# A change to a kernel

A Trainium2 kernel in raw Bass. Each change is traced through the code before it is run; then its result is given, and at the end why.

## The inputs

The reference program's inputs, by name, type and shape:

~~~text
x: float32 [2, 2048, 512]
ctx_1024: float32 [2, 128, 512]
L0_attn_Wq: float32 [512, 512]
L0_attn_bq: float32 [512]
L0_attn_Wk: float32 [512, 512]
L0_attn_bk: float32 [512]
L0_attn_Wv: float32 [512, 512]
L0_attn_bv: float32 [512]
L0_attn_Wbeta: float32 [16, 512]
L0_attn_bbeta: float32 [16]
L0_attn_Wo: float32 [512, 512]
L0_attn_bo: float32 [512]
L0_attn_wq_conv: float32 [512, 4]
L0_attn_bq_conv: float32 [512]
L0_attn_wk_conv: float32 [512, 4]
L0_attn_bk_conv: float32 [512]
L0_attn_wv_conv: float32 [512, 4]
L0_attn_bv_conv: float32 [512]
L0_attn_norm_w: float32 [32]
L0_xattn_Wq: float32 [512, 1024]
L0_xattn_Wk: float32 [512, 1024]
L0_xattn_Wv: float32 [512, 1024]
L0_xattn_Wo: float32 [1024, 512]
L0_ffn_clip_x: float32 [1]
L0_ffn_clip_down: float32 [1]
L0_ffn_w_gate: float32 [1408, 512]
L0_ffn_w_up: float32 [1408, 512]
L0_ffn_w_down: float32 [512, 1408]
L1_attn_time_decay: float32 [512]
L1_attn_time_first: float32 [512]
L1_attn_time_mix_k: float32 [1, 1, 512]
L1_attn_time_mix_v: float32 [1, 1, 512]
L1_attn_time_mix_r: float32 [1, 1, 512]
L1_attn_W_k: float32 [512, 512]
L1_attn_W_v: float32 [512, 512]
L1_attn_W_r: float32 [512, 512]
L1_attn_W_o: float32 [512, 512]
L1_xattn_Wq: float32 [512, 512]
L1_xattn_bq: float32 [512]
L1_xattn_Wk: float32 [512, 512]
L1_xattn_bk: float32 [512]
L1_xattn_Wv: float32 [512, 512]
L1_xattn_bv: float32 [512]
L1_xattn_Wo: float32 [512, 512]
L1_xattn_bo: float32 [512]
L1_ffn_Wq: float32 [512, 512]
L1_ffn_routers: float32 [255, 512]
L1_ffn_leaf_keys: float32 [256, 512]
L1_ffn_leaf_values: float32 [256, 512]
L1_ffn_Wout_w: float32 [512, 512]
L1_ffn_Wout_b: float32 [512]
~~~

## The kernel

This version passes the check below. Parts that the changes do not touch are left out, as marked.

~~~python
import itertools
import math
from contextlib import ExitStack
import concourse.bass as bass
from concourse import mybir
P = 128
F32 = mybir.dt.float32
BF16 = mybir.dt.bfloat16
ALU = mybir.AluOpType
ACT = mybir.ActivationFunctionType
AX = mybir.AxisListType.X
B, S, D = 2, 2048, 512
KB = D // P
# ... lines 14 to 17 left out
        self.index, self.parity, self.steps, self.lowest = index, parity, steps, lowest
    def back(self, k):
        return Tile(self.index - k, (self.parity - k) % 2, self.steps, self.lowest - k)
# ... lines 21 to 23 left out
    def slot(self):
        return slice(self.index, self.index + 1) if isinstance(self.index, int) else bass.ds(self.index, 1)
# ... lines 26 to 48 left out
def wait(eng, sem, n, per, plus):
    value = n.index * per + plus
    assert isinstance(value, int) or n.lowest * per + plus > 0, (n.lowest, per, plus)
    if not isinstance(value, int) or value > 0:
        eng.wait_ge(sem, value)
class Chain:
    def __init__(self, eng, sem, n, per):
        self.eng, self.sem, self.n, self.per, self.count = eng, sem, n, per, 0
# ... lines 57 to 61 left out
    def link(self, instruction):
        self.did(instruction)
        self.settle()
    def end(self):
        assert self.count == self.per, (self.count, self.per)
class Memory:
    def __init__(self, nc, ctx, phase):
        self.nc, self.ctx, self.phase, self.sems = nc, ctx, phase, []
        ctx.callback(self.end)
    def sbuf(self, name, shape, dt=F32):
        return self.ctx.enter_context(self.nc.sbuf_tensor(f"{self.phase}_{name}", shape, dt))
    def psum(self, name, shape, dt=F32):
        return self.ctx.enter_context(self.nc.psum_tensor(f"{self.phase}_{name}", shape, dt))
    def sem(self, name):
        handle = self.nc.alloc_semaphore(f"{self.phase}_{name}")
        self.sems.append(handle)
        return handle
    def end(self):
        self.nc.clear_and_free_semaphores(self.sems)
        self.nc.all_engine_barrier()
class Landing:
    def __init__(self, nc, name, stores):
        self.sem, self.value = nc.alloc_semaphore(f"{name}_landed"), 16 * stores
# ... lines 85 to 106 left out
        self.passed = m.sem(f"{name}_passed")
# ... lines 108 to 136 left out
    def finish(self, dve, n, r, target):
        if r == 0:
            wait(dve, self.rooted, n, self.ROOT_OPS, self.ROOT_OPS)
        dve.tensor_scalar(target, self.y[:, r], self.moments[:, r, 0:1], self.rstd[:, r:r + 1],
                          ALU.subtract, ALU.mult).then_inc(self.done, 1)
# ... lines 142 to 164 left out
    def finish(self, act, n, r, target):
        wait(act, self.rooted, n, self.ROOT_OPS, self.ROOT_OPS)
        act.activation(target, self.y[:, r], ACT.Identity, bias=self.shift[:, r:r + 1], scale=self.rstd[:, r:r + 1]).then_inc(self.finished, 1)
# ... lines 168 to 201 left out
        self.new, self.newT = tile("new", [P, B, D]), tile("newT", [P, KB, B, P])
        self.sums = self.conv[:, PAIRS * B * P:PAIRS * B * P + B * D].rearrange("p (b n) -> p b n", b=B)
        self.ones = self.beta_w[:, 0]
        self.bias = self.beta_w[:, 1:3]
def delta_rule_attention(nc, x_in, xT_in, weights, consts, x_out, xT_out, both, landing):
    w = weights
    STEPS = S // P
    LAG = 3
    with ExitStack() as ctx:
        m = Memory(nc, ctx, "delta")
        sb, ps, sem = m.sbuf, m.psum, m.sem
        NAMES = ("k", "q", "v")
# ... lines 214 to 224 left out
        ident = sb("ident", [P, P])
# ... lines 226 to 253 left out
        new, newT = both.new, both.newT
        norm = ScaledNorm(m, "norm", B)
        banks = ps("banks", [P, 8, 512])
        b_read, b_kk, b_state, b_out, b_proj = banks[:, 0:2], banks[:, 2:4], banks[:, 4], banks[:, 5], banks[:, 6:8]
        loaded, beta_here, out_here, ready, passed = (sem(k) for k in ("loaded", "beta_here", "out_here", "ready", "passed"))
        w_here = [sem(f"w{k}_here") for k in NAMES]
        xT_here = [sem(f"xT_here{i}") for i in range(2)]
        x_here, new_stored, newT_stored = sem("x_here"), sem("new_stored"), sem("newT_stored")
        projected, betas_made, kk_made, predicted, updated, stepped, read, summed, newT_made = (sem(k) for k in (
            "projected", "betas_made", "kk_made", "predicted", "updated", "stepped", "read", "summed", "newT_made"))
        lined, first_made, taps_made, beta_done, silued, rooted, u_kept, o_squared, o_kept, o_rooted, newT_kept = (sem(k) for k in (
            "lined", "first_made", "taps_made", "beta_done", "silued", "rooted", "u_kept", "o_squared", "o_kept", "o_rooted", "newT_kept"))
# ... lines 266 to 272 left out
        turned = [sem(f"{k}_turned") for k in NAMES]
        wv_here, wk_here, wq_here, first_here = (sem(k) for k in ("values_w_here", "keys_w_here", "queries_w_here", "first_here"))
        next_made, next_kept, filled_made, counted, ones_made = (sem(k) for k in ("next_made", "next_kept", "filled_made", "counted", "ones_made"))
        VALUES, KEYS = 4 * B, PAIRS
# ... lines 277 to 297 left out
        def slot(n, i):
            return product[:, (n.parity + i) % 2]
# ... lines 300 to 305 left out
        with nc.Block() as block:
# ... lines 307 to 694 left out
            def _(act):
# ... lines 696 to 765 left out
                def finish(n, b):
                    wait(act, new_stored, n, 16, 0)
                    wait(act, newT_made, n, B, 0)
                    norm.finish(act, n, b, new[:, b])
# ... lines 770 to 778 left out
                def step(n):
                    t1, t2, t3, t4 = n.back(1), n.back(2), n.back(3), n.back(4)
                    filling, draining, last = n.index == STEPS, n.index == STEPS + 1, n.index == STEPS + 3
# ... lines 782 to 908 left out
            def _(dve):
# ... lines 910 to 932 left out
                def turn(n, i):
                    if i == 2:
                        wait(dve, silued, n, 1, 1)
                        to = v_tok[:, n.parity]
                    else:
# ... lines 938 to 940 left out
                        to = (k_tok[:, n.parity], squares[:, 1])[i]
# ... lines 942 to 972 left out
                def substitute(n, k):
# ... lines 974 to 978 left out
                    parts, to = flat(squares[:, 0])[:, 0:rows * j].rearrange("p (i c) -> p i c", i=rows), t_sys[:, j + 1:, 0:j]
# ... lines 980 to 1136 left out
HALF = CH // 2
UNITS = B * 2
MASKED = -1e30
def context_attention(nc, x_in, xT_in, weights, consts, x_out, xT_out, both, later, landing, next_landing):
    w = weights
    STEPS = S // P
    LAG = 3
    HCOLS = HALF * CTX
    with ExitStack() as ctx:
        m = Memory(nc, ctx, "ctxatt")
        sb, ps, sem = m.sbuf, m.psum, m.sem
        m.sems.append(landing.sem)
        wq, wo, kT, v, bias = both.wq, both.wo, both.kT, both.v, both.bias
        ident = later.ident
        half = sb("half", [P, B])
        eps = sb("eps", [P, B])
        banks = ps("banks", [P, 8, 512])
# ... lines 1154 to 1158 left out
        top = sb("top", [P, 2, HALF])
# ... lines 1160 to 1163 left out
        newT = [both.newT, later.last[:, B * D:2 * B * D].rearrange("p (k b t) -> p k b t", k=KB, b=B)]
# ... lines 1165 to 1172 left out
        newT_stored = [sem(f"newT_stored{i}") for i in range(2)]
        columns_here, ident_made = sem("columns_here"), sem("ident_made")
        wo_here, ready = sem("wo_here"), sem("ready")
        passed = sem("passed")
        projected, scored, pT_made, attended, summed, newT_made = (sem(k) for k in (
            "projected", "scored", "pT_made", "attended", "summed", "newT_made"))
        q_kept, exped, pT_kept, newT_kept = (sem(k) for k in ("q_kept", "exped", "pT_kept", "newT_kept"))
# ... lines 1180 to 1192 left out
        with nc.Block() as block:
            @block.sync
            def _(sp):
# ... lines 1196 to 1209 left out
                def step(n):
# ... lines 1211 to 1228 left out
                    if t := n.back(LAG + 1):
                        wait(sp, newT_kept, t, B, B)
                        sp.sem_inc(passed, 1)
                        to = xT_out[t.index // 2, :, :, :, (t.index % 2) * P:(t.index % 2 + 1) * P]
# ... lines 1233 to 1242 left out
            def _(pool):
                pool.memset(half[:], -0.5)
                pool.memset(eps[:], LN_EPS)
                pool.memset(minus_magic[:], -MAGIC).then_inc(ready, 1)
                def step(n):
                    if t := n.back(2):
                        norm.root(pool, t, eps, half)
                pipelined(pool, STEPS, LAG, step, 2)
            @block.tensor
            def _(pe):
# ... lines 1253 to 1323 left out
            def _(act):
# ... lines 1325 to 1365 left out
            def _(dve):
# ... lines 1367 to 1395 left out
                def finish(n):
                    c = Chain(dve, norm.done, n, norm.OPS)
                    c.count = norm.SUMMED
                    wait(dve, newT_made, n, B, -B)
                    if not isinstance(n.index, int):
                        dve.wait_ge(new_stored[n.parity], (n.index - n.parity) * 8)
                    elif n.index >= 2:
                        dve.wait_ge(new_stored[n.parity], n.index // 2 * 16)
                    if n.index == 0:
                        landing.settle(dve)
                    norm.scale(dve, c, n, [new[n.parity][:, b] for b in range(B)])
                    wait(dve, norm.done, n, norm.OPS, norm.OPS)
                    dve.tensor_reduce(tops[:, n.slot()], new[n.parity][:, :, :].rearrange("p b c -> p (b c)"), AX, ALU.max,
                                      apply_absolute_value=True).then_inc(topped, 1)
# ... lines 1410 to 1428 left out
                def clip_piece(q):
                    dve.wait_ge(w_rounded, 2 * q + 2)
                    for k, b in blocks(q):
                        dve.tensor_scalar(later.whole[k][:, b], later.whole[k][:, b], QMAX, -QMAX - 1.0, ALU.min, ALU.max).then_inc(w_clipped, 1)
# ... lines 1433 to 1454 left out
FI = 1408
IB = FI // P
QMAX = 127.0
MAGIC = 1.5 * 2.0 ** 23
FT = 256
FCOLS = B * FT
FSTEPS = S // FT
FROWS = FCOLS // P
# ... lines 1463 to 1469 left out
        self.ident = tile("ident", [P, P])
        self.identb = tile("identb", [P, P], BF16)
        self.clip = tile("clip", [P, 2])
        self.tops = tile("tops", [P, S // P])
        self.xT = tile("xT", [P, KB * FCOLS])
        self.last = tile("last", [P, IB * D // 2])
def quantised_feed_forward(nc, x_in, xT_in, weights, consts, h_dram, x_out, xT_out, later, decay, landing, next_landing):
    w = weights
    with ExitStack() as ctx:
        m = Memory(nc, ctx, "ffn")
        sb, ps, sem = m.sbuf, m.psum, m.sem
        m.sems.append(landing.sem)
        downT = later.last[:].bitcast(BF16).rearrange("p (i n) -> p i n", i=IB)
        whole_down = sb("whole_down", [P, KB, FI], BF16)
        diag = sb("diag", [P, KB, P])
        down_scale = sb("down_scale", [P, D])
        clip, ident, identb = later.clip, later.ident, later.identb
        h_scale = sb("h_scale", [P, 1])
        h_inv = sb("h_inv", [P, 1])
        h_tops = sb("h_tops", [P, FSTEPS, IB])
        minus_magic = sb("minus_magic", [P, 1])
        ones = sb("ones", [P, P])
        half = sb("half", [P, FROWS])
        eps = sb("eps", [P, FROWS])
        hid = sb("hid", [P, 2, IB, FCOLS])
        banks = ps("banks", [P, 8, 512])
# ... lines 1496 to 1500 left out
        with ExitStack() as ctx2:
            m2 = Memory(nc, ctx2, "ffnh")
            sb2, sem2 = m2.sbuf, m2.sem
            NAMES = ("gate", "up")
            turnedT = {k: sb2(f"{k}T", [P, KB, FI], BF16) for k in NAMES}
            whole, scale = later.whole, later.scale
            raw_down = sb2("raw_down", [P, KB, FI])
            scale_down, inv_down = sb2("scale_down", [P, KB]), sb2("inv_down", [P, KB])
            tops, top, top_row = later.tops, sb2("top", [P, 1]), sb2("top_row", [1, P + 1])
            x_scale, x_inv = sb2("x_scale", [P, 1]), sb2("x_inv", [P, 1])
            xT_sb = [later.xT, sb2("xT", [P, KB * FCOLS])]
            silu = decay.last[:, 0:4 * FCOLS].rearrange("p (i n) -> p i n", i=4)
            xq = decay.last[:, 4 * FCOLS:8 * FCOLS].bitcast(BF16).rearrange("p (i k n) -> p i k n", i=2, k=KB)
            BLOCKS = [(k, b) for b in range(IB) for k in NAMES]
            down_here = sem2("down_here")
# ... lines 1516 to 1522 stand in the diff
            scaled, rounded, clipped, gated, upped = (sem2(k) for k in ("scaled", "rounded", "clipped", "gated", "upped"))
            silued, hidden = sem2("silued"), sem2("hidden")
            with nc.Block() as block:
                @block.sync
                def _(sp):
                    def step(n):
                        first = isinstance(n.index, int) and n.index == 0
                        second = isinstance(n.index, int) and n.index == 1
                        if first:
                            sp.sem_inc(x_here[0], 16)
                        elif n:
                            wait(sp, rounded, n, 1, -1)
                            sp.sem_inc(passed, 1)
                            sp.dma_start(xT_sb[n.parity][:], xT_view[n.slot()].rearrange("s p n -> (s p) n")).then_inc(x_here[n.parity], 16)
                        if second:
                            landing.settle(sp)
                            sp.dma_start(raw_down[:], w["down"].rearrange("(b p) n -> p b n", p=P)).then_inc(down_here, 16)
                        if isinstance(n.index, int) and n.index in (FSTEPS, FSTEPS + 1):
                            for i in (2 * (n.index - FSTEPS), 2 * (n.index - FSTEPS) + 1):
                                decay.load_matrix(sp, i, decay_here)
                        t = n.back(2)
                        if t and not (isinstance(t.index, int) and t.index >= FSTEPS - KEPT):
                            for i in range(IB):
                                wait(sp, hidden, t, IB, i + 1)
                                sp.sem_inc(passed, 1)
                                sp.dma_start(h_view[t.slot(), :, i, :].rearrange("s p n -> (s p) n"), hid[:, t.parity, i]).then_inc(stored[t.parity], 16)
                    pipelined(sp, FSTEPS, 2, step)
                    for i in range(2):
                        sp.wait_ge(stored[i], 16 * IB * ((FSTEPS - KEPT) // 2))
                @block.gpsimd
                def _(pool):
# ... lines 1554 to 1560 stand in the diff
                    def x_scales():
                        dve.tensor_reduce(top[:], tops[:], AX, ALU.max).then_inc(topped, 1)
                        dve.wait_ge(top_turned, 1)
                        c.link(dve.tensor_reduce(top_row[:, P:P + 1], banks[0:1, 7, 0:P], AX, ALU.max))
                        dve.tensor_copy(top_row[:, 0:P], top_row[:, P:P + 1].to_broadcast([1, P])).then_inc(topped, 1)
                        dve.wait_ge(top_turned, 2)
                        dve.wait_ge(clip_done, 1)
                        c.link(dve.scalar_tensor_tensor(x_scale[:], banks[:, 7, P:P + 1], 1.0 / QMAX, clip[:, 0:1], ALU.mult, ALU.mult))
                        dve.sem_inc(topped, 1)
                        c.link(dve.reciprocal(x_inv[:], x_scale[:]))
                    def scales(of, inverse, rows):
                        c.link(dve.tensor_reduce(of, rows, AX, ALU.max, apply_absolute_value=True))
                        c.link(dve.tensor_scalar(of, of, 1.0 / QMAX, None, ALU.mult))
                        c.link(dve.reciprocal(inverse, of))
                    def scale_outputs():
                        for k in NAMES:
                            dve.tensor_scalar(scale[k][:], scale[k][:], x_scale[:], None, ALU.mult).then_inc(scales_done, 1)
                    def scale_down_block(b):
                        if b == 0:
# ... lines 1580 to 1589 stand in the diff
                            dve.wait_ge(w_turned, g + 1)
                            src = banks[:, g % 8, 0:4 * P // 2].bitcast(BF16).rearrange("p (k n) -> p k n", k=KB)
                            dve.tensor_copy(turnedT["up"][:, :, b * P:(b + 1) * P], src).then_inc(w_kept["up"], 1)
                    def scale_x(n):
                        here(dve, x_here, n, 16)
                        x = xT_sb[n.parity][:]
                        dve.tensor_scalar(x, x, x_inv[:], MAGIC, ALU.mult, ALU.add).then_inc(scaled, 1)
                    def clip_x(n):
                        wait(dve, rounded, n, 1, 1)
                        x = xq[:, n.parity].rearrange("p k n -> p (k n)")
                        dve.tensor_scalar(x, x, QMAX, -QMAX - 1.0, ALU.min, ALU.max).then_inc(clipped, 1)
                    def hide(n, i):
                        wait(dve, upped, n, IB, i + 1)
                        wait(dve, silued, n, IB, i + 1)
                        if i == 0:
                            gone(dve, stored, n, 16 * IB)
# ... lines 1606 to 1612 stand in the diff
                        if first:
                            x_scales()
                        if first:
                            scale_x(n)
                            scale_outputs()
                            keep_turned(range(8))
                            clip_x(n)
                            keep_turned(range(8, IB))
                            dve.wait_ge(scales_done, len(NAMES))
                        if t := n.back(1):
                            for i in range(IB):
                                hide(t, i)
                                if i > 0:
                                    top_of(t, i - 1)
                                if n and i == 3:
                                    scale_x(n)
                                if n and i == 8:
                                    clip_x(n)
                                if rest is not None and i in (2, 4):
                                    scale_down_block(2 * rest + i // 4)
                                if rest is not None and i in (7, 9):
# ... lines 1634 to 1639 stand in the diff
                        act.activation(clip[:], clip[:], ACT.Sigmoid).then_inc(clip_done, 1)
                        act.wait_ge(ready, 1)
                    def keep_turned(blocks):
                        for b in blocks:
                            g = BLOCKS.index(("gate", b))
                            act.wait_ge(w_turned, g + 1)
                            src = banks[:, g % 8, 0:4 * P // 2].bitcast(BF16).rearrange("p (k n) -> p k n", k=KB)
                            act.activation(turnedT["gate"][:, :, b * P:(b + 1) * P], src, ACT.Copy).then_inc(w_kept["gate"], 1)
                    def round_x(n):
                        wait(act, scaled, n, 1, 1)
                        wait(act, upped, n, IB, -IB)
                        act.activation(xq[:, n.parity].rearrange("p k n -> p (k n)"), xT_sb[n.parity][:],
                                       ACT.Identity, bias=minus_magic[:]).then_inc(rounded, 1)
                    def round_down(b):
                        act.wait_ge(down_scaled, b + 1)
                        act.activation(whole_down[:, b], raw_down[:, b], ACT.Identity, bias=minus_magic[:]).then_inc(down_rounded, 1)
                    def step(n):
# ... lines 1657 to 1660 left out
                        if first:
                            keep_turned(range(4))
                            round_x(n)
                            keep_turned(range(4, IB))
                            act.wait_ge(scales_done, len(NAMES))
                        if t := n.back(1):
                            for i in range(IB):
                                wait(act, gated, t, IB, i + 1)
                                if i >= 4:
                                    wait(act, hidden, t, IB, i - 3)
                                else:
                                    wait(act, hidden, t, IB, max(j for j in range(IB) if j % 4 == i) + 1 - IB)
                                act.activation(silu[:, i % 4], banks[:, i % 4], ACT.Silu, scale=scale["gate"][:, i:i + 1]).then_inc(silued, 1)
                                if n and i == 5:
# ... lines 1675 to 1681 stand in the diff
                        for g, (k, b) in enumerate(BLOCKS):
                            if g == 1:
                                pe.wait_ge(topped, 1)
                                pe.transpose(banks[0:1, 7, 0:P], top[:], ident[:]).then_inc(top_turned, 1)
                            if g == 4:
                                pe.wait_ge(topped, 2)
                                pe.transpose(banks[:, 7, P:P + 1], top_row[:, 0:P], ident[0:1, 0:1]).then_inc(top_turned, 1)
                            if g == 7:
                                pe.wait_ge(topped, 3)
                            if g >= 8:
                                pe.wait_ge(w_kept[k], (g - 8) // 2 + 1)
                            out = banks[:, g % 8, 0:4 * P // 2].bitcast(BF16)
                            for j in range(KB):
                                mm = pe.transpose(out[:, j * P:(j + 1) * P], whole[k][:, b, j * P:(j + 1) * P], identb[:])
                            mm.then_inc(w_turned, 1)
                        for k in NAMES:
                            pe.wait_ge(w_kept[k], IB)
                    def step(n):
                        if t := n.back(1):
                            wait(pe, clipped, t, 1, 1)
                            for i in range(IB):
                                last = i - 4 if i >= 4 else max(j for j in range(IB) if j % 4 == i) - IB
                                wait(pe, silued, t, IB, last + 1)
                                wait(pe, hidden, t, IB, last + 1)
                                for to, k, done in ((banks[:, i % 4], "gate", gated), (banks[:, 4 + i % 4], "up", upped)):
# ... lines 1707 to 1755 stand in the diff
            hq = sb2("hq", [P, 2, IB, FCOLS], BF16)
            x_sb = sb2("x", [P, 2, FROWS, D])
            new = [sb2("new", [P, FROWS, D]), decay.last[:, 0:FROWS * D].rearrange("p (r n) -> p r n", r=FROWS)]
            newT = [later.xT[:].rearrange("p (k n) -> p k n", k=KB), decay.last[:, FROWS * D:2 * FROWS * D].rearrange("p (k n) -> p k n", k=KB)]
            zero = sb2("zero", [P, KB * B])
            added = sem2("added")
            sums = later.whole["gate"][:, 0:2 * FROWS].rearrange("p b n -> p (b n)").bitcast(F32)
            norm = Norm(m2, "norm", FROWS, added, sums.rearrange("p (r n) -> p r n", r=FROWS))
            h_here = [[sem2(f"h_here{i}_{j}") for i in range(2)] for j in range(2)]
            x_here = [sem2(f"x_here{i}") for i in range(2)]
            new_stored = [sem2(f"new_stored{i}") for i in range(2)]
            newT_stored = [sem2(f"newT_stored{i}") for i in range(2)]
            zeroed, zero_stored, passed = sem2("zeroed"), sem2("zero_stored"), sem2("passed")
            scaled, rounded, clipped, multiplied, weighed = (sem2(k) for k in ("scaled", "rounded", "clipped", "multiplied", "weighed"))
            newT_made, newT_kept = sem2("newT_made"), sem2("newT_kept")
            x_view = x_in.rearrange("(b s h p) c -> s p b h c", b=B, p=P, h=FT // P)
            x_out_view = x_out.rearrange("(b s h p) c -> s p b h c", b=B, p=P, h=FT // P)
            PARTS = 2
            part = [slice(0, 6), slice(6, IB)]
            def place(t):
                if isinstance(t.index, int) and t.index < KEPT:
                    return Tile(t.index + FSTEPS - KEPT, t.parity, t.steps, t.lowest)
                return t.back(KEPT)
            with nc.Block() as block:
                @block.sync
                def _(sp):
                    sp.wait_ge(zeroed, 1)
                    with nc.allow_non_contiguous_dma(reason="the column before the first token, once"):
                        sp.dma_start(xT_out[:, :, :, 0:1].rearrange("p k b t -> p (k b) t"), zero[:].unsqueeze(2)).then_inc(zero_stored, 16)
                    def step(n):
                        if n and not (isinstance(n.index, int) and n.index < KEPT):
                            for j in range(PARTS):
                                wait(sp, rounded, n, PARTS, j + 1 - 2 * PARTS)
                                sp.sem_inc(passed, 1)
                                sp.dma_start(hid[:, n.parity, part[j]], h_view[place(n).slot(), :, part[j], :].rearrange("s p i n -> (s p) i n")).then_inc(h_here[j][n.parity], 16)
                        if t := n.back(1):
                            wait(sp, added, t, FROWS, -FROWS)
# ... lines 1793 to 1810 stand in the diff
                            sp.wait_ge(zero_stored, 16)
                            sp.wait_ge(newT_stored[KEPT % 2], 16 * (KEPT // 2 + 1))
                            decay.load_first_columns(sp, xT_out, decay_here)
                    pipelined(sp, FSTEPS, 4, step, 2)
                    for i in range(2):
                        sp.wait_ge(new_stored[i], 16 * B * (FSTEPS // 2 - i))
                        sp.wait_ge(newT_stored[i], 16 * (FSTEPS // 2 - i))
                    sp.wait_ge(decay_here, 16 * decay.LOADS)
                @block.gpsimd
                def _(pool):
                    pool.memset(zero[:], 0.0).then_inc(zeroed, 1)
                    def add(n):
                        here(pool, x_here, n, 16 * B)
                        for r in range(FROWS):
                            wait(pool, weighed, n, FROWS, r + 1)
                            pool.tensor_tensor(norm.y[:, r], norm.y[:, r], x_sb[:, n.parity, r], ALU.add).then_inc(added, 1)
                    def step(n):
                        if t := n.back(1):
                            add(t)
                            norm.root(pool, t, eps, half)
                    pipelined(pool, FSTEPS, 3, step)
                @block.vector
                def _(dve):
                    def scale_h(n, j):
# ... lines 1835 to 1837 left out
                        dve.tensor_scalar(h, h, h_inv[:], MAGIC, ALU.mult, ALU.add).then_inc(scaled, 1)
                    def clip_h(n, j):
                        wait(dve, rounded, n, PARTS, j + 1)
                        h = hq[:, n.parity, part[j]].rearrange("p i n -> p (i n)")
                        dve.tensor_scalar(h, h, QMAX, -QMAX - 1.0, ALU.min, ALU.max).then_inc(clipped, 1)
                    def weigh(n, r):
                        wait(dve, multiplied, n, FROWS, r + 1)
                        if r == 0:
                            wait(dve, norm.done, n, norm.OPS, 0)
                        dve.tensor_tensor(norm.y[:, r], banks[:, r], down_scale[:], ALU.mult).then_inc(weighed, 1)
# ... lines 1848 to 1851 left out
                    def finish(n):
                        c = Chain(dve, norm.done, n, norm.OPS)
                        c.count = norm.MOMENTS
                        wait(dve, newT_made, n, FROWS, -FROWS)
                        gone(dve, new_stored, n, 16 * B)
                        norm.apply(dve, c, n, [new[n.parity][:, r] for r in range(FROWS)])
# ... lines 1858 to 1880 left out
                def _(act):
                    def step(n):
                        if n:
                            wait(act, multiplied, n, FROWS, -FROWS)
                            for j in range(PARTS):
                                wait(act, scaled, n, PARTS, j + 1)
                                act.activation(hq[:, n.parity, part[j]].rearrange("p i n -> p (i n)"), hid[:, n.parity, part[j]].rearrange("p i n -> p (i n)"),
                                               ACT.Identity, bias=minus_magic[:]).then_inc(rounded, 1)
                        if t := n.back(2):
                            gone(act, newT_stored, t, 16)
                            for r in range(FROWS):
                                wait(act, newT_made, t, FROWS, r + 1)
                                act.activation(newT[t.parity][:, :, r * P:(r + 1) * P], banks[:, 4 + r].rearrange("p (k t) -> p k t", k=KB), ACT.Copy).then_inc(newT_kept, 1)
                    pipelined(act, FSTEPS, 3, step)
                @block.tensor
# ... lines 1896 to 1905 stand in the diff
                            wait(pe, norm.done, t, norm.OPS, norm.OPS)
                            for r in range(FROWS):
                                wait(pe, newT_kept, t, FROWS, r + 1 - FROWS)
                                for k in range(KB):
                                    mm = pe.transpose(banks[:, 4 + r, k * P:(k + 1) * P], new[t.parity][:, r, k * P:(k + 1) * P], ident[:])
                                mm.then_inc(newT_made, 1)
                    pipelined(pe, FSTEPS, 3, step)
WT = P
WCOLS = B * WT
WSTEPS = S // WT
WROWS = WCOLS // P
QUADS = 2
UQ = KB // QUADS
# ... lines 1919 to 1923 left out
class DecayWeights:
# ... lines 1925 to 1928 left out
    def reserve(self):
        self.last = self.tile("last", [P, 4 * B * D], longer=True)
# ... lines 1931 to 1947 left out
def decaying_average(nc, x_in, xT_in, pre, later, x_out, xT_out, landing, next_landing):
    with ExitStack() as ctx:
        m = Memory(nc, ctx, "wkv")
        sb, ps, sem = m.sbuf, m.psum, m.sem
        m.sems.append(landing.sem)
        mats, mix, decay, first, ident = pre.mats, pre.mix, pre.decay, pre.first, later.ident
# ... lines 1954 to 1961 left out
        top = sb("top", [P, QUADS, UQ, B, WT + 2])
# ... lines 1963 to 1980 left out
        newT = pre.last[:, 2 * rows_size:3 * rows_size].rearrange("p (k r t) -> p k r t", k=KB, r=WROWS)
        norm = ScaledNorm(m, "norm", WROWS, None, pre.last[:, 3 * rows_size:].rearrange("p (r n) -> p r n", r=WROWS))
        banks = ps("banks", [P, 8, 512])
# ... lines 1984 to 1988 left out
        newT_stored = sem("newT_stored")
        new_stored, passed = [sem(f"new_stored{i}") for i in range(2)], sem("passed")
        shared, mixed_done = sem("shared"), sem("mixed_done")
        k_made, v_made, r_made, projected, newT_made = (sem(k) for k in ("k_made", "v_made", "r_made", "projected", "newT_made"))
        key_kept, r_kept, gate_made, newT_kept = (sem(k) for k in ("key_kept", "r_kept", "gate_made", "newT_kept"))
# ... lines 1994 to 2010 left out
        def bank(i, q):
# ... lines 2012 to 2014 left out
        with nc.Block() as block:
            @block.sync
            def _(sp):
# ... lines 2018 to 2030 left out
                def store(n):
                    last = n.index == WSTEPS - 1
                    wait(sp, newT_kept, n, WROWS, WROWS)
                    to = xT_out[:, :, :, bass.ds(n.index * WT, WT)]
# ... lines 2035 to 2050 left out
            def _(pool):
# ... lines 2052 to 2095 left out
            def _(pe):
# ... lines 2097 to 2150 left out
                def step(n):
                    t1, t2, t3, t4, t5 = n.back(1), n.back(2), n.back(3), n.back(4), n.back(5)
                    ending, last = n.index == WSTEPS + 2, n.index == WSTEPS + 3
# ... lines 2154 to 2184 left out
            def _(act):
# ... lines 2186 to 2224 left out
                def finish(n, r):
                    wait(act, newT_made, n, WROWS, r + 1 - 2 * WROWS)
                    if n.index == r == 0:
                        landing.settle(act)
                    gone(act, new_stored, n, 16)
                    norm.finish(act, n, r, new[:, n.parity, r])
# ... lines 2231 to 2292 left out
            def _(dve):
# ... lines 2294 to 2297 left out
                def mix_in(n, i, k):
                    wait(dve, shared, n, SHARES, i * KB + k + 1)
                    to = mixed[:, n.parity, i, k]
# ... lines 2301 to 2328 left out
                def average(n, q, op):
# ... lines 2330 to 2353 left out
                    else:
                        c.settle()
                        wait(dve, projected, n, WROWS, -WROWS)
                        to = oT[:, n.parity, q * UQ:(q + 1) * UQ].rearrange("p u n -> p (u n)")
# ... lines 2358 to 2376 left out
                def step(n):
                    t1, t2, t3, t4 = n.back(1), n.back(2), n.back(3), n.back(4)
                    ending, last = n.index == WSTEPS + 2, n.index == WSTEPS + 3
# ... lines 2380 to 2457 left out
XH, XD = 16, 32
XJ = CTX // XH
LEAVES = 256
DEPTH = 8
# ... lines 2462 to 2470 left out
        self.ident = tile("ident", [P, P])
# ... lines 2472 to 2487 left out
def strided_attention_and_tree(nc, x_in, xT_in, weights, pre, out, landing):
    w = weights
    STEPS = S // P
    with ExitStack() as ctx:
        m = Memory(nc, ctx, "tree")
        sb, ps, sem = m.sbuf, m.psum, m.sem
# ... lines 2494 to 2500 left out
        ident, bo_row, cT, cols, mask = pre.ident, pre.bo_row, pre.cT, pre.cols, pre.mask
# ... lines 2502 to 2504 left out
        ones = sb("ones", [P, B, 1])
# ... lines 2506 to 2508 left out
        all_banks = ps("banks", [P, 8, 512])
        banks = [all_banks[:, i] for i in range(8)]
# ... lines 2511 to 2515 left out
        made, kept = sem("made"), sem("kept")
        TREE_LOADS = 5
        QUERY, BIAS, VALUE, ROUTER, LEAF = 0, KB, KB + 1, KB + 1 + B, 2 * KB + 1 + B
        PRODUCTS = LEAF + LEAVES // P
        PRODUCT_BANKS = (0, 1, 2, 3, 4, 5, 6, 4, 7, 5, 4, 7, 5)
# ... lines 2521 to 2526 left out
        top = sb("top", [P, B * XH])
# ... lines 2528 to 2550 left out
        with nc.Block() as block:
            @block.sync
            def _(sp):
                def block_rows(x):
                    return x.rearrange("(k p) n -> p k n", p=P)
                def load_weights():
                    for to, k in ((mats["fq"], "fq"), (routersT, "routersT"), (leafT, "leafT"), (mats["outT"], "outT")):
                        sp.dma_start(to[:], block_rows(w[k])).then_inc(tree_here, 16)
                    sp.dma_start(wb_row[:], w["wb"].rearrange("(a n) -> a n", a=1)).then_inc(tree_here, 16)
                def load_columns(n):
                    if n.index == 2:
                        landing.settle(sp)
                    wait(sp, scored, n, 1, -1)
                    columns = xT_in[:, :, :, bass.ds(n.index * P, P)]
                    sp.dma_start(xT_sb[:, n.parity].rearrange("p k b t -> p (k b) t"), columns.rearrange("p k b t -> p (k b) t")).then_inc(xT_here[n.parity], 16)
                def load_rows(n):
                    wait(sp, norm_a.done, n, norm_a.OPS, norm_a.SUMMED - 2 * norm_a.OPS)
                    sp.dma_start(x_sb[:, n.parity], x_view[bass.ds(n.index * P, P)]).then_inc(x_here[n.parity], 16)
                def store(n):
                    wait(sp, norm_f.finished, n, B, B)
                    sp.dma_start(out_view[bass.ds(n.index * P, P)], o_sb[:, n.parity]).then_inc(stored[n.parity], 16)
                def step(n):
                    t1, t2, t3, t4, t5, t6 = n.back(1), n.back(2), n.back(3), n.back(4), n.back(5), n.back(6)
                    if n:
                        load_columns(n)
                    if n.index == 0:
                        load_weights()
                    if t1:
                        load_rows(t1)
                    if t6:
                        store(t6)
                unrolled(sp, STEPS, 6, step)
                for i in range(2):
                    sp.wait_ge(stored[i], 16 * (STEPS // 2))
            @block.gpsimd
            def _(pool):
                pool.memset(half[:], -0.5)
                pool.memset(eps[:], LN_EPS)
                pool.memset(zero[:], 0.0)
                pool.memset(center[:], 0.5).then_inc(ready, 1)
                pool.memset(ones[:], 1.0).then_inc(ready, 1)
                pool.memset(ones_row[:], 1.0)
                pool.memset(share_row[:], 1.0 / XH).then_inc(ready, 1)
                def step(n):
                    t1, t2, t3, t4, t5, t6, t7 = n.back(1), n.back(2), n.back(3), n.back(4), n.back(5), n.back(6), n.back(7)
                    if t7:
                        norm_f.root(pool, t7, eps, half, zero)
                    if t3:
                        norm_a.root(pool, t3, eps, half, zero)
                unrolled(pool, STEPS, 7, step)
            @block.tensor
            def _(pe):
                def product(i):
                    bank = banks[PRODUCT_BANKS[i]]
# ... lines 2605 to 2963 left out
~~~

## The check

Each version is built for the chip and then run in the instruction-level simulator with its race detector on. The run must end, and the outputs must be finite and agree with the reference within bounds. A version can fail by a data race, a semaphore race, a deadlock, NaN or inf, wrong values, a read of memory that it has not written, or a refusal by the build. The simulator fills memory that was never written with NaN and refuses most reads of bytes that still belong to an earlier tile. The race detector takes semaphore waits and drains, with what follows from them, as order. Queue order serves between TensorE's matmuls and transposes, except in the row-tile case below; on another engine it does not order a compute instruction's write after an earlier compute instruction's read, whatever the distance. It also counts as data races, when nothing orders them, two engines on one PSUM bank and 32-partition quadrant, reads included; two matmuls from different row tiles of one tiling mode into one bank and quadrant; and two Pool instructions in which different Q7 cores both read or both write the same 16 partitions, the cores being counted from each operand's start partition. A wait on an engine's compute instruction covers its earlier compute instructions. Most reads of SBUF or PSUM bytes last written under another tensor's name are refused, padding included.

## Change 1, to the kernel above

~~~diff
--- before.py
+++ after.py
@@ -1516,7 +1516,17 @@
             clip_done, chain, topped, top_turned, ready, scales_done = (sem2(k) for k in ("clip_done", "chain", "topped", "top_turned", "ready", "scales_done"))
             w_turned = sem2("w_turned")
             w_kept = {k: sem2(f"{k}_kept") for k in NAMES}
-            down_scaled, down_rounded = sem2("down_scaled"), sem2("down_rounded")
+            down_scaled, down_rounded, down_clipped = sem2("down_scaled"), sem2("down_rounded"), sem2("down_clipped")
+            down_turned, down_kept, down_copied = sem2("down_turned"), sem2("down_kept"), sem2("down_copied")
+            ones_made, diag_made, diag_summed = sem2("ones_made"), sem2("diag_made"), sem2("diag_summed")
+            h_topped, h_ranked, h_turned = sem2("h_topped"), sem2("h_ranked"), sem2("h_turned")
+            h_top, h_row = sb2("h_top", [P, 1]), sb2("h_row", [1, P + 1])
+            DOWN_BANKS = (3, 0, 4, 1, 5, 2)
+            COPIED = (1, 3, 5)
+            DIAG_BANK, TOP_BANK = 6, 7
+            LAST = (FSTEPS - 1) * IB
+            def down_block(i):
+                return banks[:, DOWN_BANKS[i % 6], 0:4 * P // 2].bitcast(BF16)
             x_here = [sem2(f"x_here{i}") for i in range(2)]
             stored = [sem2(f"stored{i}") for i in range(2)]
             passed = sem2("passed")
@@ -1554,7 +1564,7 @@
                     pool.memset(minus_magic[:], -MAGIC).then_inc(ready, 1)
                     pool.memset(half[:], -0.5)
                     pool.memset(eps[:], LN_EPS)
-                    pool.memset(ones[:], 1.0)
+                    pool.memset(ones[:], 1.0).then_inc(ones_made, 1)
                 @block.vector
                 def _(dve):
                     c = Chain(dve, chain, Tile(0, 0, 1, 0), 10 ** 6)
@@ -1580,10 +1590,10 @@
                             dve.wait_ge(down_here, 16)
                         scales(scale_down[:, b:b + 1], inv_down[:, b:b + 1], raw_down[:, b])
                         dve.tensor_scalar(raw_down[:, b], raw_down[:, b], inv_down[:, b:b + 1], MAGIC, ALU.mult, ALU.add).then_inc(down_scaled, 1)
-                        dve.tensor_scalar(diag[:, b], ident[:], scale_down[:, b:b + 1], None, ALU.mult)
+                        dve.tensor_scalar(diag[:, b], ident[:], scale_down[:, b:b + 1], None, ALU.mult).then_inc(diag_made, 1)
                     def clip_down_block(b):
                         dve.wait_ge(down_rounded, b + 1)
-                        dve.tensor_scalar(whole_down[:, b], whole_down[:, b], QMAX, -QMAX - 1.0, ALU.min, ALU.max)
+                        dve.tensor_scalar(whole_down[:, b], whole_down[:, b], QMAX, -QMAX - 1.0, ALU.min, ALU.max).then_inc(down_clipped, 1)
                     def keep_turned(blocks):
                         for b in blocks:
                             g = BLOCKS.index(("up", b))
@@ -1606,7 +1616,24 @@
                         dve.scalar_tensor_tensor(hid[:, n.parity, i], banks[:, 4 + i % 4], scale["up"][:, i:i + 1], silu[:, i % 4], ALU.mult, ALU.mult).then_inc(hidden, 1)
                     def top_of(n, i):
                         wait(dve, hidden, n, IB, i + 1)
-                        dve.tensor_reduce(h_tops[:, n.slot(), i], hid[:, n.parity, i], AX, ALU.max, apply_absolute_value=True)
+                        dve.tensor_reduce(h_tops[:, n.slot(), i], hid[:, n.parity, i], AX, ALU.max, apply_absolute_value=True).then_inc(h_topped, 1)
+                    def copy_down(i):
+                        dve.wait_ge(down_turned, i + 1)
+                        dve.tensor_copy(downT[:, i, :], down_block(i)).then_inc(down_copied, 1)
+                    def scale_hidden():
+                        dve.wait_ge(h_topped, FSTEPS * IB)
+                        dve.tensor_reduce(h_top[:], h_tops[:].rearrange("p s i -> p (s i)"), AX, ALU.max).then_inc(h_ranked, 1)
+                        copy_down(COPIED[0])
+                        copy_down(COPIED[1])
+                        dve.wait_ge(h_turned, 1)
+                        c.link(dve.tensor_reduce(h_row[:, P:P + 1], banks[0:1, TOP_BANK, 0:P], AX, ALU.max))
+                        dve.tensor_copy(h_row[:, 0:P], h_row[:, P:P + 1].to_broadcast([1, P])).then_inc(h_ranked, 1)
+                        copy_down(COPIED[2])
+                        dve.wait_ge(h_turned, 2)
+                        c.link(dve.scalar_tensor_tensor(h_scale[:], banks[:, TOP_BANK, P:P + 1], 1.0 / QMAX, clip[:, 1:2], ALU.mult, ALU.mult))
+                        c.link(dve.reciprocal(h_inv[:], h_scale[:]))
+                        dve.wait_ge(diag_summed, 1)
+                        dve.tensor_scalar(down_scale[:], banks[:, DIAG_BANK], h_scale[:], None, ALU.mult)
                     def step(n):
                         first = isinstance(n.index, int) and n.index == 0
                         rest = n.index - 2 if isinstance(n.index, int) and 2 <= n.index < 4 else None
@@ -1634,6 +1661,7 @@
                                     clip_down_block(2 * rest + i // 9)
                             top_of(t, IB - 1)
                     pipelined(dve, FSTEPS, 2, step)
+                    scale_hidden()
                 @block.scalar
                 def _(act):
                     def prepare():
@@ -1675,7 +1703,13 @@
                                     round_x(n)
                                 if rest is not None and i in (5, 7):
                                     round_down(2 * rest + i // 7)
+                    def keep_down(i):
+                        act.wait_ge(down_turned, i + 1)
+                        act.activation(downT[:, i, :], down_block(i), ACT.Copy).then_inc(down_kept, 1)
                     pipelined(act, FSTEPS, 2, step)
+                    for i in range(IB):
+                        if i not in COPIED:
+                            keep_down(i)
                 @block.tensor
                 def _(pe):
                     def turn_weights():
@@ -1707,49 +1741,49 @@
                                     for j in range(KB):
                                         mm = pe.matmul(to, turnedT[k][:, j, i * P:(i + 1) * P], xq[:, t.parity, j], start=j == 0, stop=j == KB - 1)
                                     mm.then_inc(done, 1)
+                    def turn_down(i):
+                        if i == 0:
+                            pe.wait_ge(down_clipped, KB)
+                            pe.wait_ge(silued, LAST + 8)
+                        elif i == 1:
+                            pe.wait_ge(silued, LAST + 9)
+                        elif i == 2:
+                            pe.wait_ge(hidden, LAST + 9)
+                        elif i == 3:
+                            pe.wait_ge(silued, LAST + 10)
+                        elif i == 4:
+                            pe.wait_ge(hidden, LAST + 10)
+                        elif i == 5:
+                            pe.wait_ge(silued, LAST + 11)
+                        elif i - 6 in COPIED:
+                            pe.wait_ge(down_copied, COPIED.index(i - 6) + 1)
+                        else:
+                            pe.wait_ge(down_kept, i - 6 - len([j for j in COPIED if j < i - 6]) + 1)
+                        for k in range(KB):
+                            mm = pe.transpose(down_block(i)[:, k * P:(k + 1) * P], whole_down[:, k, i * P:(i + 1) * P], identb[:])
+                        mm.then_inc(down_turned, 1)
+                    def sum_diag():
+                        pe.wait_ge(ones_made, 1)
+                        pe.wait_ge(diag_made, KB)
+                        pe.wait_ge(hidden, LAST + 11)
+                        for k in range(KB):
+                            mm = pe.matmul(banks[:, DIAG_BANK, k * P:(k + 1) * P], ones[:], diag[:, k], start=True, stop=True)
+                        mm.then_inc(diag_summed, 1)
+                    def finish():
+                        for i in range(6):
+                            turn_down(i)
+                        sum_diag()
+                        pe.wait_ge(h_ranked, 1)
+                        pe.transpose(banks[0:1, TOP_BANK, 0:P], h_top[:], ident[:]).then_inc(h_turned, 1)
+                        turn_down(6)
+                        turn_down(7)
+                        pe.wait_ge(h_ranked, 2)
+                        pe.transpose(banks[:, TOP_BANK, P:P + 1], h_row[:, 0:P], ident[0:1, 0:1]).then_inc(h_turned, 1)
+                        for i in range(8, IB):
+                            turn_down(i)
                     turn_weights()
                     pipelined(pe, FSTEPS, 2, step)
-        with ExitStack() as ctx2:
-            m2 = Memory(nc, ctx2, "ffns")
-            top, top_row = m2.sbuf("top", [P, 1]), m2.sbuf("top_row", [1, P + 1])
-            chain, top_turned, turned, kept = m2.sem("chain"), m2.sem("top_turned"), m2.sem("turned"), m2.sem("kept")
-            with nc.Block() as block:
-                @block.vector
-                def _(dve):
-                    dve.tensor_reduce(top[:], h_tops[:].rearrange("p s i -> p (s i)"), AX, ALU.max).then_inc(chain, 1)
-                    dve.wait_ge(top_turned, 1)
-                    dve.tensor_reduce(top_row[:, P:P + 1], banks[0:1, 7, 0:P], AX, ALU.max).then_inc(chain, 1)
-                    dve.wait_ge(chain, 2)
-                    dve.tensor_copy(top_row[:, 0:P], top_row[:, P:P + 1].to_broadcast([1, P])).then_inc(chain, 1)
-                    dve.wait_ge(top_turned, 2)
-                    dve.scalar_tensor_tensor(h_scale[:], banks[:, 7, P:P + 1], 1.0 / QMAX, clip[:, 1:2], ALU.mult, ALU.mult).then_inc(chain, 1)
-                    dve.wait_ge(chain, 4)
-                    dve.reciprocal(h_inv[:], h_scale[:]).then_inc(chain, 1)
-                    dve.wait_ge(turned, 1)
-                    dve.tensor_scalar(down_scale[:], banks[:, 0], h_scale[:], None, ALU.mult).then_inc(chain, 1)
-                @block.tensor
-                def _(pe):
-                    for k in range(KB):
-                        mm = pe.matmul(banks[:, 0, k * P:(k + 1) * P], ones[:], diag[:, k], start=True, stop=True)
-                    mm.then_inc(turned, 1)
-                    pe.wait_ge(chain, 1)
-                    pe.transpose(banks[0:1, 7, 0:P], top[:], ident[:]).then_inc(top_turned, 1)
-                    for i in range(IB):
-                        bank = 1 + i % 6
-                        if i == 3:
-                            pe.wait_ge(chain, 3)
-                            pe.transpose(banks[:, 7, P:P + 1], top_row[:, 0:P], ident[0:1, 0:1]).then_inc(top_turned, 1)
-                        if i >= 6:
-                            pe.wait_ge(kept, i - 5)
-                        out = banks[:, bank, 0:4 * P // 2].bitcast(BF16)
-                        for k in range(KB):
-                            mm = pe.transpose(out[:, k * P:(k + 1) * P], whole_down[:, k, i * P:(i + 1) * P], identb[:])
-                        mm.then_inc(turned, 1)
-                @block.scalar
-                def _(act):
-                    for i in range(IB):
-                        act.wait_ge(turned, i + 2)
-                        act.activation(downT[:, i, :], banks[:, 1 + i % 6, 0:4 * P // 2].bitcast(BF16), ACT.Copy).then_inc(kept, 1)
+                    finish()
         with ExitStack() as ctx2:
             m2 = Memory(nc, ctx2, "ffnd")
             sb2, sem2 = m2.sbuf, m2.sem
@@ -1793,18 +1827,18 @@
                             sp.sem_inc(passed, 1)
                             for b in range(B):
                                 sp.dma_start(x_sb[:, t.parity, b * FT // P:(b + 1) * FT // P], x_view[place(t).slot(), :, b].rearrange("s p h c -> (s p) h c")).then_inc(x_here[t.parity], 16)
+                        if t := n.back(4):
+                            last = isinstance(t.index, int) and t.index == FSTEPS - 1
+                            wait(sp, newT_kept, t, FROWS, FROWS)
+                            sp.sem_inc(passed, 1)
+                            to = xT_out[:, :, :, bass.ds(place(t).index * FT + 1, FT)]
+                            sp.dma_start(to.rearrange("p k b t -> p (k b) t"), newT[t.parity][:, :, :].rearrange("p k (b t) -> p (k b) t", b=B)).then_inc(next_landing.sem if last else newT_stored[t.parity], 16)
                         if t := n.back(3):
                             last = isinstance(t.index, int) and t.index == FSTEPS - 1
                             wait(sp, norm.done, t, norm.OPS, norm.OPS)
                             sp.sem_inc(passed, 1)
                             for b in range(B):
                                 sp.dma_start(x_out_view[place(t).slot(), :, b].rearrange("s p h c -> (s p) h c"), new[t.parity][:, b * FT // P:(b + 1) * FT // P]).then_inc(next_landing.sem if last else new_stored[t.parity], 16)
-                        if t := n.back(4):
-                            last = isinstance(t.index, int) and t.index == FSTEPS - 1
-                            wait(sp, newT_kept, t, FROWS, FROWS)
-                            sp.sem_inc(passed, 1)
-                            to = xT_out[:, :, :, bass.ds(place(t).index * FT + 1, FT)]
-                            sp.dma_start(to.rearrange("p k b t -> p (k b) t"), newT[t.parity][:, :, :].rearrange("p k (b t) -> p (k b) t", b=B)).then_inc(next_landing.sem if last else newT_stored[t.parity], 16)
                         if isinstance(n.index, int) and n.index == FSTEPS:
                             decay.load_vectors(sp, decay_here)
                         if isinstance(n.index, int) and n.index == FSTEPS + 1:
@@ -1896,10 +1930,12 @@
                 def _(pe):
                     def step(n):
                         if t := n.back(1):
-                            wait(pe, clipped, t, PARTS, PARTS)
+                            wait(pe, clipped, t, PARTS, 1)
                             for r in range(FROWS):
                                 wait(pe, weighed, t, FROWS, r + 1 - FROWS)
                                 for i in range(IB):
+                                    if r == 0 and i == part[1].start:
+                                        wait(pe, clipped, t, PARTS, PARTS)
                                     mm = pe.matmul(banks[:, r], hq[:, t.parity, i, r * P:(r + 1) * P], downT[:, i], start=i == 0, stop=i == IB - 1)
                                 mm.then_inc(multiplied, 1)
                         if t := n.back(2):
~~~

### Trace

**Step 1. Hunks in order.**
- ffnh names: nine semaphores, tiles `h_top` [128,1] and `h_row` [1,129], bank tables, `LAST` = 7·11 = 77.
- Pool: the `ones` memset now increments `ones_made`.
- DVE down blocks: `diag_made`, `down_clipped`.
- DVE `top_of` gains `h_topped`; new `copy_down` and `scale_hidden`, the latter called after the loop.
- ACT: `keep_down` for i not in (1,3,5), after the loop.
- PE: `turn_down`, `sum_diag`, `finish` after the loop; the ffns phase is removed.
- ffnd SP: the xT store of `n.back(4)` moves ahead of the x store of `n.back(3)`.
- ffnd PE: `clipped` is waited for in two parts.

**Step 2. Are the PSUM banks free when `turn_down` first writes them?** In the last trip, chunk i uses gate bank i%4 and up bank 4+i%4. The last users are bank 3: i=7; 0: i=8; 1: i=9; 2: i=10; 4: i=8; 5: i=9; 6: i=10; 7: i=7.
- i=0, bank 3, waits `silued` 85, which is seven trips plus the silu of chunk 7.
- i=1, bank 0: `silued` 86, chunk 8. i=3, bank 1: 87. i=5, bank 2: 88.
- i=2, bank 4: `hidden` 86, chunk 8. i=4, bank 5: `hidden` 87.
- `sum_diag`, bank 6: `hidden` 88.

Gate banks are read by ACT's Silu and up banks by DVE's `hide`, so each wait names the right reader. No two reading engines share a bank in the last trip.

**Step 3. Second use of the banks.** ACT keeps 0,2,4,6,7,8,9,10 in that order; DVE copies 1,3,5.
- i=6, bank 3: `down_kept` 0−0+1 = 1, block 0.
- i=7, bank 0: `down_copied` 1, block 1.
- i=8, bank 4: 2−1+1 = 2, block 2 is ACT's second.
- i=9, bank 1: `down_copied` 2, block 3.
- i=10, bank 5: 4−2+1 = 3, block 4 is ACT's third.

Every count lands on the reader of that same bank. Readers wait `down_turned` i+1, incremented by PE alone, in order.

**Step 4. Bank 7.** The first `h_top` transpose waits `h_ranked` 1. DVE issues that reduce after `h_topped` reaches 8·11 = 88: in each trip `top_of` covers i−1 for i=1..10, then `IB - 1`, so eleven. That wait also follows `hide` of chunk 7, the last bank 7 reader. DVE reads row 0 after `h_turned` 1, links it, copies, and increments `h_ranked` to 2. Only then does PE write column P, with one contraction row. The hazard between DVE's read and PE's write in bank 7 is therefore closed by a semaphore and not by queue order. The read of column P waits `h_turned` 2.

**Step 5. Same-engine reads on DVE.** The Trainium skill's page on VectorE says its drain does not make a read-after-write safe. `h_tops` reads wait `h_topped`; `h_row[:, P:P + 1]` is read after `c.link`; `h_scale` is read by `reciprocal` after a link and by the `down_scale` product after two. `c` uses absolute `chain` counts; its links lie in `x_scales`, in `scales` called for static `rest`, and here, so the Python count matches the executed one. `clip[:, 1:2]` was covered by `dve.wait_ge(clip_done, 1)`.

**Step 6. Inputs on PE.** `whole_down` is clipped four times: `2 * rest + i // 9` for rest 0,1 and i 7,9 gives 0,1,2,3, so `down_clipped` reaches KB=4. `diag_made` likewise reaches 4 from `2 * rest + i // 4`. `ones_made` orders Pool's memset. The four diag matmuls have `start=True, stop=True` on disjoint columns; the PSUM page says start clears bits and not data, so the earlier columns survive.

**Step 7. Is `later.last` free when ACT and DVE write `downT` inside ffnh?** The context phase stored `newT[1]` from it, and the last store lands on `landing.sem`. Formerly a block boundary stood between. Now only `landing.settle(sp)` waits. SP then starts the `raw_down` load, which increments `down_here`; DVE waits `down_here` 16 before block 0. ACT waits `down_turned`, PE before that waits `down_clipped`, and that follows `down_here`. The order is transitive to both writers. In ffnh `silu` and `xq` live in `decay.last`, not here, and the matrix loads are separate. Nothing else printed touches it.

**Step 8. Can the tail deadlock?** PE's first six turns need only silu, hide and clip, none of which depend on the tail. DVE gives `h_ranked` 1, then copies blocks 1 and 3 (already turned), then waits `h_turned` 1. PE sends that after `sum_diag`, needing only `hidden`. PE's turn 7 needs copy 1, issued before DVE's wait. `h_ranked` 2 follows; block 5 was turned earlier. Turns 8 to 10 need ACT's blocks 2 and 4 and DVE's copy 3. No cycle.

**Step 9. Legality and removed phase.** DVE and ACT read bf16 from PSUM, allowed by the PSUM page; `down_block` is [128,512] bf16, as is `downT[:, i, :]`. bf16 transposes write 128 contiguous elements from even starts, so pairs stay aligned. `down_scale`, `h_inv` and `downT` are next read in ffnd, after the block ends. New space is 4 + 516 bytes before padding; the total cannot be formed from what is printed.

**Step 10. ffnd stores swapped.** At SP step n, `newT_kept` of n−4 needs ACT's step n−2, whose `gone` needs the store of n−6, issued at SP step n−2. The h and x loads it depends on are from steps at or before n−1 as far as printed; DVE's `step` is left out. The x store of n−3 is merely delayed by a wait for an older item. The decay column load stays below both stores, and the final counts per semaphore are unchanged.

**Step 11. ffnd PE split wait.** For t=0: `clipped` 1, chunks 0..5 in r=0, then at i = `part[1].start` = 6 `clipped` 2, chunks 6..10; r=1..3 need no more. For t=7: 15, then 16. The count is right if DVE clips part 0 first; its step is left out, though `rounded` comes from ACT in that order. The hq reuse remains guarded by `multiplied`, incremented after i=10.

**Step 12. Weighing.** No fault was met. The riskiest new access is the write of `downT` over `later.last` without a block barrier, closed by `landing.settle(sp)` before the load behind `dve.wait_ge(down_here, 16)`. Remaining doubt lies in the unseen SBUF total and DVE's ffnd step. The forecast is a pass.

Verdict before the run: it passes the check (chance of passing: 87 in 100).

### Result

The version passed the check. It also gave the right result on a Trainium2 chip.

## Why change 1 passed

A near version failed with a data race:

~~~text
RaceCondition: Single-core race (core 0)
READ(ffn_ones) without proper synchronization with prior op WRITE(ffn_ones) which is Pool instruction #295, but this READ is only synchronized with Pool instructions through #292.
Prior Instruction I-28103 :  PL Memset out=[dt.float32@ffn_ones_set:[[128, 128], [1, 128]]] mode=Const constant=1065353216 
Current Instruction I-29929 :  PE Matmult wait:S[ffnh_hidden]>=88 out=[dt.float32@ffn_banks_set+3072:[[4096, 128], [1, 128]]] in=[dt.float32@ffn_diag_set:[[512, 128], [1, 128]], dt.float32@ffn_ones_set:[[128, 128], [1, 128]]] start_tensor_calc=True stop_tensor_calc=True tile_size=(128, 128) tile_position=(0, 0) 
~~~

From that version to this one:

~~~diff
--- before.py
+++ after.py
@@ -1519,5 +1519,5 @@
             down_scaled, down_rounded, down_clipped = sem2("down_scaled"), sem2("down_rounded"), sem2("down_clipped")
             down_turned, down_kept, down_copied = sem2("down_turned"), sem2("down_kept"), sem2("down_copied")
-            diag_made, diag_summed = sem2("diag_made"), sem2("diag_summed")
+            ones_made, diag_made, diag_summed = sem2("ones_made"), sem2("diag_made"), sem2("diag_summed")
             h_topped, h_ranked, h_turned = sem2("h_topped"), sem2("h_ranked"), sem2("h_turned")
             h_top, h_row = sb2("h_top", [P, 1]), sb2("h_row", [1, P + 1])
@@ -1565,5 +1565,5 @@
                     pool.memset(half[:], -0.5)
                     pool.memset(eps[:], LN_EPS)
-                    pool.memset(ones[:], 1.0)
+                    pool.memset(ones[:], 1.0).then_inc(ones_made, 1)
                 @block.vector
                 def _(dve):
@@ -1764,4 +1764,5 @@
                         mm.then_inc(down_turned, 1)
                     def sum_diag():
+                        pe.wait_ge(ones_made, 1)
                         pe.wait_ge(diag_made, KB)
                         pe.wait_ge(hidden, LAST + 11)
~~~

The easiest place to break is the first TensorE read of `ones` inside the ffnh block. Pool fills it with `pool.memset(ones[:], 1.0)`, and `sum_diag` multiplies by it. Before the change that matmul stood in the separate ffns phase. The ffnh `Memory.end`, with its `all_engine_barrier()`, came between. With the phase folded in, only a semaphore can order the pair. The version has `.then_inc(ones_made, 1)` on that memset and `pe.wait_ge(ones_made, 1)` before the matmuls.

The near version lacks both, and its message names the pair: READ(ffn_ones) by a PE Matmult against the Pool Memset, Pool instruction #295, ordered only through #292. The code fits: the first memset, of `minus_magic`, increments `ready`, which ACT awaits. `half`, `eps` and `ones` follow it as the next three, so #292 plus three is #295. The Matmult's own wait, `S[ffnh_hidden]>=88`, does not reach later Pool work.

The rule comes from the check and the message: an access on another engine needs a wait that covers the write. The architecture page likewise says engines synchronize only through semaphores. The PSUM bank waits, recounted as 85 to 88 for `silued` and 86 to 88 for `hidden`, each name the bank's last reader.

The trace in hindsight. The forecast was right. Step 6 decided it with "`ones_made` orders Pool's memset", though step 12 ranked the `downT` write as riskier.

Step 1 is false: "nine semaphores". The diff adds ten: `down_clipped`, `down_turned`, `down_kept`, `down_copied`, `ones_made`, `diag_made`, `diag_summed`, `h_topped`, `h_ranked`, `h_turned`. Step 8 is false: `sum_diag`, "needing only `hidden`". It also waits for `ones_made` 1 and `diag_made` 4; neither depends on the tail, so its no-cycle finding stands.

Steps 5 and 7 rest on left-out bodies of `Chain` and `Landing`, steps 10 and 11 on the unseen DVE step in ffnd. The pass settles the doubts about SBUF space and that step for this check.

To carry over. When a phase is folded into an earlier one and its closing barrier goes, list every buffer the moved instructions read, constants set once by Pool included, and find a semaphore wait, a drain or a remaining barrier that covers each write.
